# A change to a kernel

A Trainium2 kernel in raw Bass. Each change is traced through the code before it is run; then its result is given, and at the end why.

## The inputs

From the reference program:

~~~python
kernel_name = 'mk_flamingo_gated_d1_seqx_r2_6286e2'
~~~

The reference program's inputs, by name, type and shape:

~~~text
x: float32 [8, 224, 512]
ctx_768: float32 [8, 750, 384]
g_xattn: float32 [1]
g_ffn: float32 [1]
L0_xattn_Wq: float32 [512, 1024]
L0_xattn_Wk: float32 [384, 1024]
L0_xattn_Wv: float32 [384, 1024]
L0_xattn_Wo: float32 [1024, 512]
L0_xattn_bo: float32 [512]
L0_ffn_fast_b: float32 [16, 16]
L0_ffn_w_fc: float32 [2048, 512]
L0_ffn_w_proj: float32 [512, 2048]
L0_ffn_u: float32 [2048, 16]
L0_ffn_v: float32 [16, 512]
L0_ffn_gate: float32 []
~~~

## The kernel

This version passes the check below. Parts that the changes do not touch are left out, as marked.

~~~python
from contextlib import ExitStack
import numpy as np
import concourse.bass as bass
from concourse import mybir
F32 = mybir.dt.float32
F16 = mybir.dt.float16
BF16 = mybir.dt.bfloat16
I32 = mybir.dt.int32
ALU = mybir.AluOpType
ACT = mybir.ActivationFunctionType
AX = mybir.AxisListType
ABSMAX = bass.bass_isa.ReduceOp.absmax
P = 128
B, NQ, D = 8, 224, 512
NK, DC = 750, 384
H, DH, HID, R = 16, 64, 2048, 16
INNER = H * DH
T = B * NQ
QT = NQ // 2
KT, NKT = 125, NK // 125
KH = NK // 2
GH = H // 2
DCH, CCH, ICH, HCH = D // P, DC // P, INNER // P, HID // P
TT, ST = 2 * NQ, 4
SUB = TT // ST
NTILES = T // TT
# ... lines 27 to 30 left out
X_EXP = 11
# ... lines 32 to 34 left out
def pow2_scale(v, own, amax, field, scale, inverse, exponent_sum=268):
# ... lines 36 to 38 left out
    own(v.tensor_scalar(scale.bitcast(I32), field, 23, None, ALU.logical_shift_left))
    own(v.tensor_scalar(field, field, -1.0, 254.0, ALU.mult, ALU.add))
    own(v.tensor_scalar(inverse.bitcast(I32), field, 23, None, ALU.logical_shift_left))
POW2_STEPS = 6
class Own:
    def __init__(self, eng, sem, start=0):
        self.eng, self.sem, self.start, self.n = eng, sem, start, 0
    def __call__(self, instruction):
        self.n += 1
# ... lines 48 to 54 stand in the diff
        last = v.bn_aggr(mean_var[:, s, :], stats[:, s, :])
    own(last)
    var, sq = work[:, 0, :], work[:, 1, :]
    y = y_bits.bitcast(F32)
    v.tensor_scalar(work[:, 2, :], mean_var[:, :, 0], -1.0, None, ALU.mult)
    own(v.tensor_scalar(var, mean_var[:, :, 1], EPS, None, ALU.add))
    own(v.tensor_scalar(y_bits, var.bitcast(I32), 1, None, ALU.logical_shift_right))
    own(v.tensor_scalar(y_bits, y_bits, -1.0, float(INV_SQRT_MAGIC), ALU.mult, ALU.add))
    for step in range(3):
        own(v.tensor_tensor(sq, y, y, ALU.mult))
        own(v.tensor_tensor(sq, sq, var, ALU.mult))
        own(v.tensor_scalar(sq, sq, -0.5, 1.5, ALU.mult, ALU.add))
        last = v.tensor_tensor(y, y, sq, ALU.mult)
        if step < 2:
            own(last)
    return last
NORM_STEPS = 5 + 11
def normalise_rows(eng, x, work, y_bits, out, subtiles):
    for s in subtiles:
        last = eng.tensor_scalar(out[:, s, :], x[:, s, :], work[:, 2, s:s + 1], y_bits.bitcast(F32)[:, s:s + 1],
                                 ALU.add, ALU.mult)
    return last
def flamingo_block(nc, x, ctx_t, g_xattn, g_ffn, wq, wk, wv, wo, bo, fast_b_t, w_fc, w_proj, u, v_low, gate, out):
    x_tiles = x.rearrange("(i s p) d -> i p s d", s=ST, p=SUB)
# ... lines 79 to 82 left out
    with ExitStack() as keep:
        def sb(name, shape, dt, ctx=keep):
            return ctx.enter_context(nc.sbuf_tensor(name, shape, dt))
        def sem(name, ctx=keep):
            return ctx.enter_context(nc.semaphore(name))
        ps = keep.enter_context(nc.psum_tensor("ps", [P, 8, 512], F32))
# ... lines 89 to 95 left out
        bo_bc = sb("bo_bc", [P, D], F32)
# ... lines 97 to 104 left out
        wo_s = sb("wo_s", [P, 2, ICH, D], F16)
# ... lines 106 to 109 left out
        attn_scale = sb("attn_scale", [P, B], F32)
        st_ctx = keep.enter_context(ExitStack())
        stage_b = sb("stage_b", [P, ICH * D], F32, st_ctx)
        ctx32 = stage_b[:, 0:CCH * NK].rearrange("p (c k) -> p c k", c=CCH)
        ctx_s = sb("ctx_s", [P, 2, CCH, NK], F16, st_ctx)
# ... lines 115 to 121 left out
        with ExitStack() as c:
# ... lines 123 to 145 left out
            xn = sb("xn", [SUB, ST, D], F32, c)
            stats = sb("q_stats", [SUB, ST, 6], F32, c)
            mean_var = sb("q_mean_var", [SUB, ST, 2], F32, c)
            work = sb("q_work", [SUB, 3, ST], F32, c)
            y_bits = sb("q_y", [SUB, ST], I32, c)
            xT = sb("xT", [P, 2, DCH, TT], F16, c)
            QO, ROW_BUFS, WQ_CUTS = 3, 4, 4
            ROWS_AT = [0, 1, 0, 1, 2, 3, 0, 1]
            q_out = sb("q_out", [P, QO, 2, TT], F16, c)
            s_x, s_normed, s_own = sem("x_in", c), sem("x_normed", c), sem("dve_own", c)
            s_factors = sem("row_factors_ready", c)
            s_full, s_high, s_free = sem("q_full", c), sem("q_high", c), sem("q_free", c)
# ... lines 158 to 171 left out
            w32 = {"wq": stage_a[:], "wk": stage_b[:, 0:CCH * INNER], "wv": stage_a[:, 0:CCH * INNER],
                   "wo": stage_b[:], "fb": fb32[:].rearrange("p c n -> p (c n)"), "ctx": stage_b[:, 0:CCH * NK]}
            halves = {n: (t[:, 0].rearrange("p c n -> p (c n)"), t[:, 1].rearrange("p c n -> p (c n)"))
                      for n, t in (("wq", wq_s), ("wk", wk_s), ("wv", wv_s), ("wo", wo_s), ("fb", fb_s), ("ctx", ctx_s))}
            scales = {n: (amax[:, k:k + 1], amax_all[:, k:k + 1], field[:, k:k + 1], w_scale[:, k:k + 1],
                          w_inv[:, k:k + 1]) for k, n in enumerate(W)}
            scales["ctx"] = (c_amax[:], c_all[:], c_field[:], c_scale[:], c_inv[:])
            USES, RING = DCH + ICH, 4
# ... lines 180 to 189 stand in the diff
            for g, spots in enumerate(([4, 5, 6, 8, 9], [8, 9, 10, 12, 13], [11, 12, 13, 15, 16], [14, 16, 17, 18, 19],
                                       [18, 19, 20, 22, 22], [21, 22, 24, 25, 26], [24, 25, 26, 28, 29],
                                       [27, 28, 29, 30, 31])):
                for spot, step in zip(spots, ("sum", "sign", "tern", "turn", "copy")):
                    beside.setdefault(spot, []).append(f"g{g}.{step}")
            for spot, step in ((31, "u.turn"), (31, "u.copy"), (31, "last")):
                beside.setdefault(spot, []).append(step)
            parts = [("norm", 0), ("apply", 0), ("side", "wq.max"), ("side", "wq.scale")]
            parts += [("use", n) for n in range(DCH)]
            parts += [("side", "wq.high"), ("side", "wq.cut")]
# ... lines 200 to 208 stand in the diff
                cols = slice(k * INNER // WQ_CUTS, (k + 1) * INNER // WQ_CUTS)
                return wq_s[:, 0, :, cols], wq_s[:, 1, :, cols], stage_a[:].rearrange("p (c n) -> p c n", c=DCH)[:, :, cols]
# ... lines 211 to 215 left out
            def _(sp):
# ... lines 217 to 227 left out
                sp.dma_start(xt[:], x_tiles[0]).then_inc(s_x, 16)
# ... lines 229 to 231 left out
                for what, n in parts:
                    if what == "apply" and n + 1 < NTILES:
                        sp.wait_ge(s_normed, n + 1)
                        sp.dma_start(xt[:], x_tiles[n + 1]).then_inc(s_x, 16)
# ... lines 236 to 240 left out
                    elif n == "wo.load":
                        sp.wait_ge(s_cut["wk"], CCH)
                        load_w("wo", wo)
                    elif n == "rows.load":
                        sp.wait_ge(s_cut["wv"], CCH)
                        load_rows(4)
                        load_rows(5)
                    elif n == "ctx.load":
                        sp.wait_ge(s_cut["wo"], DCH)
# ... lines 250 to 256 left out
            def _(pool):
# ... lines 258 to 264 left out
                for n, first in ((1, R * Z_PART.index(1)), (2, R * Z_PART.index(2))):
                    g.affine_select(out=masks[:, n:n + 1], in_=masks[:, n:n + 1], compare_op=ALU.is_ge, fill=0.0,
                                    base=-first, pattern=[[0, 1]], channel_multiplier=1).then_inc(s_const, 1)
                cuts_made = {}
                for what, n in parts:
                    if what == "apply":
                        pool.wait_ge(s_factors, n + 1)
                        if n >= 1:
                            pool.wait_ge(s_full, USES * (n - 1) + DCH)
                        normalise_rows(g, xt, work, y_bits[:], xn, range(ST)).then_inc(s_normed, 1)
# ... lines 275 to 280 left out
                    elif does == "cut" and name in ("wk", "wv", "wo"):
                        k = cuts_made[name] = cuts_made.get(name, 0) + 1
                        cols = slice((k - 1) * INNER, k * INNER)
# ... lines 284 to 290 left out
            def _(act):
# ... lines 292 to 297 left out
                act.dma_start(bo_bc[:], bo.to_broadcast([P, D])).then_inc(s_bo, 16)
                def copy_turned(t):
                    act.wait_ge(s_tfull, t + 1)
                    bank = ps[:, 4 + t % RING, :]
# ... lines 302 to 312 left out
                    a.activation(dst, src, ACT.Copy).then_inc(s_tcopied, 1)
                def store(n):
                    tile, q = n // USES, n % USES - DCH
                    k = ICH * tile + q
                    act.wait_ge(s_free, n + 1)
                    act.dma_start(q_dram[tile, q], q_out[:, k % QO]).then_inc(s_stored[k % QO], 16)
                unstored = []
                for what, n in parts:
                    if what == "use":
                        act.wait_ge(s_full, n + 1)
                        src, m = ps[:, n % RING, 0:TT], n % USES
                        if m < DCH:
                            a.activation(xT[:, 0, m, :], src, ACT.Copy, scale=2.0 ** X_EXP).then_inc(s_high, 1)
                        else:
# ... lines 327 to 329 left out
                            a.activation(q_out[:, k % QO, 0, :], src, ACT.Copy, scale=2.0 ** Q_EXP).then_inc(s_high, 1)
# ... lines 331 to 341 left out
                    if n == "wq.high":
                        act.wait_ge(s_scale[name], 1)
                        for k in range(WQ_CUTS):
                            high, _, w = wq_block(k)
                            a.activation(high, w, ACT.Copy, scale=scales[name][3]).then_inc(s_hi[name], 1)
                    elif does == "high":
                        act.wait_ge(s_scale[name], 1)
                        a.activation(halves[name][0], w32[name], ACT.Copy, scale=scales[name][3]).then_inc(s_hi[name], 1)
                    elif does == "sum":
# ... lines 351 to 355 left out
                        if g < G_FC:
                            for j in range(4):
                                cols = slice(j * D, (j + 1) * D)
# ... lines 359 to 364 left out
                    elif does == "sign":
# ... lines 366 to 368 left out
                        if g < G_FC:
                            for j in range(4):
                                cols = slice(j * D, (j + 1) * D)
# ... lines 372 to 377 left out
                    elif does == "copy":
                        first = 2 * GROUPS if name == "u" else 2 * int(name[1])
# ... lines 380 to 385 left out
            def _(dve):
                v = nc.vector
                own = Own(dve, s_own)
                def side_part(n):
# ... lines 390 to 424 left out
                            own(v.tensor_copy(w32["fb"], ps[:, 4, :]))
# ... lines 426 to 429 left out
                    elif does == "scale":
                        _, all_max, f, scale, inverse = scales[name]
# ... lines 432 to 434 left out
                    elif n == "wq.cut":
                        for k in range(WQ_CUTS):
                            high, low, w = wq_block(k)
# ... lines 438 to 444 left out
                    elif does == "sign":
                        g = int(name[1])
                        dve.wait_ge(s_mag, g + 1)
                        if g < G_FC:
                            cols, scale, width = slice(4 * g, 4 * g + 4), fc_scale[:, 4 * g:4 * g + 4], D
                        else:
                            cols, scale, width = slice(HCH + g - G_FC, HCH + g - G_FC + 1), \
                                pj_scale[:, g - G_FC:g - G_FC + 1], HID
                        own(v.tensor_scalar(scale, mag[:, cols], 1.0 / width, 1e-5, ALU.mult, ALU.max))
                        v.tensor_scalar(thr[:, cols], scale, 0.5, None, ALU.mult).then_inc(s_thr, 1)
                    elif does == "tern":
# ... lines 456 to 460 left out
                        if g < G_FC:
                            for j in range(4):
                                cols = slice(j * D, (j + 1) * D)
# ... lines 464 to 489 left out
                for what, n in parts:
                    if what == "norm":
                        dve.wait_ge(s_x, 16 * (n + 1))
                        if n >= 1:
                            dve.wait_ge(s_normed, n)
                        for s in range(ST):
                            last = v.bn_stats(stats[:, s, :], xt[:, s, :])
                        row_factors(v, own, last, stats, mean_var, work, y_bits[:]).then_inc(s_factors, 1)
                    elif what == "use":
                        dve.wait_ge(s_high, n + 1)
# ... lines 500 to 502 left out
                        v.scalar_tensor_tensor(out=dst[:, 1, :], in0=ps[:, n % RING, 0:TT], scalar=2.0 ** exp,
                                               in1=dst[:, 0, :], op0=ALU.mult, op1=ALU.subtract).then_inc(s_free, 1)
# ... lines 505 to 507 left out
            def _(pe):
                def turn(t, square):
                    if t >= RING:
                        pe.wait_ge(s_tcopied, t - RING + 1)
# ... lines 512 to 515 left out
                for what, n in parts:
                    if what == "use":
                        i, m = n // USES, n % USES
                        bank = ps[:, n % RING, 0:TT]
                        if n >= RING:
                            pe.wait_ge(s_free, n - RING + 1)
                        if m < DCH:
                            pe.wait_ge(s_normed, i + 1)
# ... lines 524 to 526 left out
                            last.then_inc(s_full, 1)
                            continue
                        q = m - DCH
                        if q == 0:
                            pe.wait_ge(s_free, n)
                        if i == 0:
                            pe.wait_ge(s_cut["wq"], q * WQ_CUTS // ICH + 1)
# ... lines 534 to 539 left out
                        last.then_inc(s_full, 1)
# ... lines 541 to 552 left out
                    elif what == "side" and n.endswith("turn"):
                        g = int(n[1])
                        if g == 0:
                            pe.wait_ge(s_amax["fb"], 1)
                        pe.wait_ge(s_tern, g + 1)
                        for k in range(2):
                            def square(m, bank):
# ... lines 560 to 563 left out
                                return nc.tensor.transpose(bank.bitcast(F16)[:, m * P:(m + 1) * P],
                                                           tern[:, col:col + P], ident16[:])
                            turn(2 * g + k, square)
                    elif n == "last":
                        pe.wait_ge(s_diag, 1)
                        pe.wait_ge(s_tcopied, 2 * GROUPS + 2)
                        for j in range(DCH):
                            last = nc.tensor.matmul(ps[:, 4, j * P:(j + 1) * P], ones[:], diag[:, j, :], start=True,
# ... lines 572 to 578 stand in the diff
                    src = o_dram.rearrange("a (i b) (c p) t -> i b a p c t", b=2, p=P)[i, b, half]
                    sp.dma_start(o_s[:, half, :, b * NQ:(b + 1) * NQ], src).then_inc(s_o_in, 16)
        with ExitStack() as c:
            keys = sb("keys", [P, 2, GH, NK], F16, c)
            vals = sb("vals", [KT, 2, NKT, GH, 2, DH], F16, c)
            q_dup = sb("q_dup", [P, 2, 2, GH, NQ], F16, c)
# ... lines 585 to 588 left out
            o_t = sb("o_t", [P, 2, 2, GH // 2, NQ], F16, c)
            row_max = sb("row_max", [QT, 2], F32, c)
            bias = sb("bias", [QT, 2], F32, c)
            row_sum = sb("row_sum", [QT, 2], F32, c)
# ... lines 593 to 601 stand in the diff
            s_scores, s_rowmax, s_bias = sem("scores_full", c), sem("row_max_done", c), sem("bias_ready", c)
            s_exp, s_inv, s_probs = sem("exp_done", c), sem("row_inv_ready", c), sem("probs_ready", c)
            s_full, s_high, s_free = sem("work_full", c), sem("work_high", c), sem("work_free", c)
            s_keys, s_vals = sem("keys_ready", c), sem("vals_ready", c)
# ... lines 606 to 615 stand in the diff
            def steps(fill):
                out = []
                for h in range(GH):
# ... lines 619 to 624 stand in the diff
            block = c.enter_context(nc.Block())
            def use_base(i, par):
                return FIRST_USES + 2 * USES_GROUP * i + USES_GROUP * par
            def for_groups(eng, group):
                with eng.Fori(0, B // 2 - 1) as pair:
# ... lines 630 to 635 left out
            def load_q(sp, tile, which, par):
                for half in range(2):
                    for rows in range(2):
                        src = q_dram.rearrange("i (g c) (m d) a (s t) -> i s g a d c m t", g=2, d=DH, s=2)[tile, which, par, half]
                        dst = q_dup[rows * DH:(rows + 1) * DH, par, half, :, :].rearrange("d (c m) t -> d c m t", m=2)
                        for m in range(2):
                            sp.dma_start(dst[:, :, m], src[:, :, m]).then_inc(s_q[par], 16)
            @block.sync
            def _(sp):
                for n in range(2):
                    sp.sem_inc(s_o[n], 32)
                load_q(sp, 0, 0, 0)
                load_q(sp, 0, 0, 1)
                sp.dma_start(ctx32[:], ctx_v[1]).then_inc(s_ctx, 16)
                def group(pair, buf, par, final):
                    i = 2 * pair + buf
                    if par == 1 and not isinstance(i, int):
                        sp.wait_ge(s_ctx_cut, i + 2)
                        sp.dma_start(ctx32[:], ctx_v[i + 2]).then_inc(s_ctx, 16)
                    if not final:
                        sp.wait_ge(s_scores, 2 * (2 * GH * i + GH * par + GH))
                        load_q(sp, pair + buf, 1 - buf, par)
                    if final and par == 1:
                        sp.wait_ge(s_full, use_base(i, par))
# ... lines 660 to 672 stand in the diff
                    pool.wait_ge(sem, value)
                    pool.sem_inc(s_pool_passed, 1)
                def reduce_ctx(b):
                    wait_counted(s_amax, b)
                    nc.gpsimd.partition_all_reduce(c_all[:], c_amax[:], P, ABSMAX).then_inc(s_all, 1)
                def normalise(head, par_h):
                    wait_counted(s_inv, head + 1)
                    for t in range(2):
                        nc.gpsimd.tensor_scalar(probs[:, par_h, t, :], probs[:, par_h, t, :], row_inv[:, t:t + 1],
                                                2.0 ** P_EXP, ALU.mult, ALU.mult).then_inc(s_probs, 1)
                def cut_outputs(i, par, c, use):
                    pair = 2 * PAIRS * i + PAIRS * par + c
                    wait_counted(s_free, use)
                    if c == 0:
                        wait_counted(s_o[par], 32 * i + 32)
# ... lines 688 to 693 left out
                pool.sem_inc(s_ocut, 2)
                normalise(0, 0)
                def group(pair, buf, par, final):
                    i = 2 * pair + buf
                    fill = not (final and par == 1)
                    for h in range(GH):
                        if fill or h < GH - 1:
# ... lines 701 to 706 stand in the diff
                for_groups(pool, group)
            @block.scalar
            def _(act):
                a = nc.scalar
                def exps(head, par_h, t):
                    act.wait_ge(s_bias, 2 * head + t + 1)
                    a.activation(probs[:, par_h, t, :].rearrange("p (n k) -> p n k", n=2), ps[0:QT, 2 * t:2 * t + 2, 0:KH],
                                 ACT.Exp, bias=bias[:, t:t + 1], scale=score_scale[0:QT, 0:1],
                                 accum_out=row_sum[:, t:t + 1]).then_inc(s_exp, 1)
# ... lines 716 to 722 stand in the diff
                        for hh in range(2):
                            last = a.activation(keys[0:DH, par, 2 * (n // 2) + hh, (n % 2) * KH:(n % 2 + 1) * KH],
                                                bank[hh * DH:(hh + 1) * DH, 0:KH], ACT.Copy, scale=2.0 ** KV_EXP)
                        last.then_inc(s_high, 1)
                    elif kind == "V":
                        a.activation(vals[:, par, n, :, 0, :], bank[0:KT, :].rearrange("p (h d) -> p h d", d=DH),
                                     ACT.Copy, scale=2.0 ** KV_EXP).then_inc(s_high, 1)
                    else:
                        a.activation(o_low[:], bank[DH:P, 0:NQ], ACT.Copy, scale=2.0 ** -P_EXP).then_inc(s_high, 1)
                def cut_ctx(b, part, buf):
                    if part == 0:
                        act.wait_ge(s_ctx_scale, b)
                    a.activation(ctx_buf[buf][:, 0, part], ctx32[:, part], ACT.Copy,
                                 scale=c_scale[:]).then_inc(s_ctx_high, 1)
                for use in range(FIRST_USES):
                    kind, n = ("K", use) if use < N_KU else ("V", use - N_KU)
# ... lines 739 to 741 left out
                def group(pair, buf, par, final):
                    i = 2 * pair + buf
                    fill = not (final and par == 1)
                    slot = FIRST_USES + USES_GROUP * par
# ... lines 746 to 755 left out
            def _(dve):
                v = nc.vector
                def maxima(head, t):
                    dve.wait_ge(s_scores, 2 * head + t + 1)
                    v.tensor_reduce(row_max[:, t:t + 1], ps[0:QT, 2 * t:2 * t + 2, 0:KH], AX.XY,
# ... lines 761 to 765 left out
                    dve.wait_ge(s_exp, 2 * head + 2)
                    v.reciprocal(row_inv[:], row_sum[:]).then_inc(s_inv, 1)
# ... lines 768 to 774 stand in the diff
                    elif kind == "K":
                        for hh in range(2):
                            cols = slice((n % 2) * KH, (n % 2 + 1) * KH)
                            head = 2 * (n // 2) + hh
                            last = v.scalar_tensor_tensor(
                                out=keys[DH:P, par, head, cols], in0=bank[hh * DH:(hh + 1) * DH, 0:KH],
                                scalar=2.0 ** KV_EXP, in1=keys[0:DH, par, head, cols], op0=ALU.mult, op1=ALU.subtract)
                        last.then_inc(s_free, 1)
                    elif kind == "V":
                        v.scalar_tensor_tensor(out=vals[:, par, n, :, 1, :],
                                               in0=bank[0:KT, :].rearrange("p (h d) -> p h d", d=DH),
                                               scalar=2.0 ** KV_EXP, in1=vals[:, par, n, :, 0, :],
                                               op0=ALU.mult, op1=ALU.subtract).then_inc(s_free, 1)
                    else:
                        rows = slice((h % 2) * DH, (h % 2 + 1) * DH)
                        v.scalar_tensor_tensor(out=o_sum[rows, (h // 2) % 2, :], in0=bank[0:DH, 0:NQ],
                                               scalar=2.0 ** -P_EXP, in1=o_low[:],
                                               op0=ALU.mult, op1=ALU.add).then_inc(s_free, 1)
# ... lines 793 to 796 left out
                def cut_ctx(b, part, buf):
                    dve.wait_ge(s_ctx_high, CCH * (b - 1) + part + 1)
                    cut = v.scalar_tensor_tensor(out=ctx_buf[buf][:, 1, part], in0=ctx32[:, part], scalar=c_scale[:],
                                                 in1=ctx_buf[buf][:, 0, part], op0=ALU.mult, op1=ALU.subtract)
                    if part == CCH - 1:
                        cut.then_inc(s_ctx_cut, 1)
                def amax_ctx(b, part):
                    if part == 0:
                        dve.wait_ge(s_ctx, 16 * b)
# ... lines 806 to 816 left out
                v.memset(bias[:], 0.0).then_inc(s_ctx_cut, 1)
                set_score_scale()
                set_attn_scale(0)
                for use in range(FIRST_USES):
                    kind, n = ("K", use) if use < N_KU else ("V", use - N_KU)
# ... lines 822 to 826 left out
                def group(pair, buf, par, final):
                    i = 2 * pair + buf
                    fill = not (final and par == 1)
                    slot = FIRST_USES + USES_GROUP * par
                    for n, (h, kind, which) in enumerate(steps(fill)):
                        head = 2 * GH * i + GH * par + h
                        more = fill or h < GH - 1
                        if kind == "T" and which == 0 and more:
                            if par == 1 and h == GH - 1:
# ... lines 836 to 838 left out
                                maxima(head + 1, t)
                        if kind == "A":
# ... lines 841 to 846 stand in the diff
                            if h in CTX_MAX:
                                amax_ctx(i + 1, CTX_MAX[h])
                            elif h == SCALE_STEP:
# ... lines 850 to 852 left out
                            elif h in CTX_CUT:
# ... lines 854 to 856 left out
            def _(pe):
                mm = nc.tensor.matmul
# ... lines 859 to 866 left out
                def project_keys(slot, n, par, buf):
                    bank = ps[:, 4 + slot % RING, 0:KH]
# ... lines 869 to 876 left out
                    last.then_inc(s_full, 1)
                def project_values(slot, n, par, buf):
                    bank = ps[0:KT, 4 + slot % RING, :]
# ... lines 880 to 886 left out
                    last.then_inc(s_full, 1)
                for use in range(FIRST_USES):
                    if use >= RING:
                        pe.wait_ge(s_free, use - RING + 1)
# ... lines 891 to 894 left out
                pe.wait_ge(s_q[0], 128)
                pe.wait_ge(s_free, 2)
                for t in range(2):
                    scores(0, 0, 0, t, True)
                def group(pair, buf, par, final):
                    i = 2 * pair + buf
                    fill = not (final and par == 1)
                    slot = FIRST_USES + USES_GROUP * par
                    base = use_base(i, par)
                    k_use = {}
                    for n, (h, kind, which) in enumerate(steps(fill)):
                        head = 2 * GH * i + GH * par + h
                        use = base + n
                        if kind == "T" and which == 0:
# ... lines 909 to 911 left out
                            elif fill:
                                pe.wait_ge(s_free, base + k_use[1] + 1)
                                pe.wait_ge(s_q[1 - par], 128 * (i + 1 + par))
# ... lines 915 to 917 left out
                        if h == 0 and kind == "K" and par == 1:
                            pe.wait_ge(s_ctx_cut, i + 2)
                        pe.wait_ge(s_free, use - RING + 1)
                        if kind == "K":
                            k_use[which] = n
# ... lines 923 to 928 stand in the diff
                                for t in range(2):
                                    last_mm = nc.tensor.transpose(
                                        bank[0:KT, k * NQ + t * QT:k * NQ + (t + 1) * QT],
                                        probs[:, h % 2, t, (2 * which + k) * KT:(2 * which + k + 1) * KT],
                                        ident[0:QT, 0:QT])
                            last_mm.then_inc(s_full, 1)
                            t_use = n
                        else:
                            pe.wait_ge(s_free, base + t_use + 1)
                            k = 0
                            for kt in range(NKT):
                                for half in range(2):
                                    last_mm = mm(ps[:, 4 + (slot + n) % RING, 0:NQ],
                                                 vals[:, par, kt, h, :, :].rearrange("p a d -> p (a d)"),
                                                 probs_t[:, half, kt, :], start=(k == 0), stop=(k == 2 * NKT - 1))
                                    k += 1
# ... lines 945 to 954 stand in the diff
            SQN = 4
            sq = sb("sq", [P, SQN, TT], F32, c)
# ... lines 957 to 961 left out
            y_out = sb("y_out", [SUB, ST, D], F32, c)
            stats = sb("f_stats", [SUB, ST, 6], F32, c)
            mean_var = sb("f_mean_var", [SUB, ST, 2], F32, c)
            work = sb("f_work", [SUB, 3, ST], F32, c)
            y_bits = sb("f_y", [SUB, ST], I32, c)
            r_amax = sb("r_amax", [P, HCH], F32, c)
            r_amax1 = sb("r_amax1", [P, 1], F32, c)
            r_all = sb("r_all", [P, 1], F32, c)
# ... lines 970 to 977 stand in the diff
            s_fc, s_relu = sem("fc_full", c), sem("relu_done", c)
            s_ramax, s_rall, s_rscale = sem("r_amax_s", c), sem("r_all_s", c), sem("r_scale_s", c)
# ... lines 980 to 982 left out
            RING_A, RING_B, USES_A, Z_STEPS = 3, 4, 3 * ST, 6
            Z_LATE = 3
# ... lines 985 to 995 stand in the diff
                    tile(i, False)
# ... lines 997 to 1011 stand in the diff
                sp.wait_ge(s_y, 16 + 16 * NTILES)
            @block.gpsimd
            def _(pool):
                g = nc.gpsimd
                def wait_counted(sem, value):
                    pool.wait_ge(sem, value)
                    pool.sem_inc(s_pool_passed, 1)
                def add_bias(i):
                    wait_counted(s_x, 16 * (i + 1))
# ... lines 1021 to 1027 stand in the diff
                    wait_counted(s_yout, i + 1)
                    g.tensor_scalar(res[:], x1[:], 1.0, 1.0, ALU.mult, ALU.mult).then_inc(s_res, 1)
                    wait_counted(s_ramax, i + 1)
                    g.partition_all_reduce(r_all[:], r_amax1[:], P, ABSMAX).then_inc(s_rall, 1)
                    if not last:
                        add_bias(i + 1)
# ... lines 1034 to 1039 left out
            def _(act):
                a = nc.scalar
                def transposed(i):
                    for d in range(DCH):
                        turn, use = use_t(i, d)
                        act.wait_ge(s_full, use + 1)
                        a.activation(xT[:, 0, d, :], ps[:, turn % RING_A, 0:TT], ACT.Copy,
                                     scale=2.0 ** X_EXP).then_inc(s_thigh, 1)
                    act.wait_ge(s_zfull, i + 1)
                    a.activation(z32[:], ps[:, 7, 0:TT], ACT.Copy, scale=z_scale[:]).then_inc(s_z32, 1)
                transposed(0)
                act.sem_inc(s_relu, RING_B)
                def tile(i, last):
                    for j in range(HCH):
                        act.wait_ge(s_fc, HCH * i + j + 1)
                        a.activation(r[:, j, :], ps[:, 3 + j % RING_B, 0:TT], ACT.Relu,
                                     scale=relu_scale[:, j:j + 1]).then_inc(s_relu, 1)
                    act.wait_ge(s_rscale, i + 1)
                    for j in range(HCH):
                        act.wait_ge(s_rlow, HCH * i + j + 1)
                        a.activation(sq[:, j % SQN, :], r[:, j, :], ACT.Square, scale=g_scale[:]).then_inc(s_sq, 1)
# ... lines 1061 to 1063 left out
            @block.vector
            def _(dve):
                v = nc.vector
# ... lines 1067 to 1074 stand in the diff
                                           scalar=attn_scale[0:SUB, bass.ds(2 * i + s // 2, 1)],
                                           in1=xr[:, s, :], op0=ALU.mult, op1=ALU.add).then_inc(s_free, 1)
# ... lines 1077 to 1083 stand in the diff
                    for d in range(DCH):
                        turn, use = use_t(i, d)
                        dve.wait_ge(s_thigh, DCH * i + d + 1)
                        v.scalar_tensor_tensor(out=xT[:, 1, d, :], in0=ps[:, turn % RING_A, 0:TT], scalar=2.0 ** X_EXP,
                                               in1=xT[:, 0, d, :], op0=ALU.mult, op1=ALU.subtract).then_inc(s_free, 1)
                    own = Own(dve, s_own_z, Z_STEPS * i)
# ... lines 1090 to 1093 left out
                    own(v.tensor_tensor(z_rest[1][:], z_rest[0][:], z_part[1][:], ALU.subtract))
                    own(v.tensor_scalar(z_acc[:], z_part[0][:], masks[:, 0:1], None, ALU.mult))
                    own(v.scalar_tensor_tensor(out=z_acc[:], in0=z_part[1][:], scalar=masks[:, 1:2], in1=z_acc[:],
# ... lines 1097 to 1105 stand in the diff
                    for j in range(HCH):
                        dve.wait_ge(s_relu, HCH * i + j + 1 + RING_B)
                        peak = v.tensor_reduce(r_amax[:, j:j + 1], r[:, j, :], AX.X, ALU.max)
                    own = Own(dve, s_own_r, (1 + POW2_STEPS) * i)
# ... lines 1110 to 1122 left out
                    dve.wait_ge(s_res, i + 1)
                    dve.wait_ge(s_y, 16 * i + 16)
                    for s in range(ST):
                        turn, use = use_y(i, s, last)
                        dve.wait_ge(s_full, use + 1)
                        v.scalar_tensor_tensor(out=y_out[:, s, :], in0=ps[0:SUB, turn % RING_A, :], scalar=g_inv[0:SUB, :],
                                               in1=proj_bc[0:SUB, :], op0=ALU.mult, op1=ALU.mult).then_inc(s_free, 1)
                        dve.wait_ge(s_free, use + 1)
# ... lines 1131 to 1136 left out
            def _(pe):
                mm = nc.tensor.matmul
                def bank_a(turn_use):
                    turn, use = turn_use
                    if turn >= RING_A:
                        pe.wait_ge(s_free, use - RING_A + 1)
                    return ps[:, turn % RING_A, :]
                def project(i):
                    pe.wait_ge(s_o_in, 64 * (i + 1))
                    for s in range(ST):
                        bank = bank_a(use_o(i, s))
                        k = 0
                        for oh, wh in ((0, 0), (0, 1), (1, 0)):
                            for d in range(ICH):
                                last = mm(bank[0:SUB, :], o_s[:, oh, d, s * SUB:(s + 1) * SUB], wo_s[:, wh, d, :],
                                          start=(k == 0), stop=(k == 3 * ICH - 1))
                                k += 1
                        last.then_inc(s_full, 1)
                def transposes(i):
                    pe.wait_ge(s_normed, i + 1)
                    for d in range(DCH):
                        bank = bank_a(use_t(i, d))
# ... lines 1159 to 1161 left out
                        last.then_inc(s_full, 1)
# ... lines 1163 to 1166 left out
                    for wh, xh in ((0, 0), (1, 0), (0, 1)):
                        if xh == 1:
                            pe.wait_ge(s_free, use_t(i, DCH - 1)[1] + 1)
# ... lines 1170 to 1174 left out
                def hidden(i):
# ... lines 1176 to 1182 left out
                    def fast(j):
                        mm(bank_b(j), u_t[:, j * P:(j + 1) * P], z[:], start=False, stop=True).then_inc(s_fc, 1)
# ... lines 1185 to 1192 left out
                def result(i, last_tile):
                    for s in range(ST):
                        bank = bank_a(use_y(i, s, last_tile))
                        for j in range(HCH):
                            if s == 0:
                                pe.wait_ge(s_rlow, HCH * i + j + 1 + SQN)
                            for half in range(2):
# ... lines 1200 to 1206 stand in the diff
                    if not last:
                        project(i + 1)
# ... lines 1209 to 1240 left out
~~~

## The check

Each version is built for the chip and then run in the instruction-level simulator with its race detector on. The run must end, and the outputs must be finite and agree with the reference within bounds. A version can fail by a data race, a semaphore race, a deadlock, NaN or inf, wrong values, a read of memory that it has not written, or a refusal by the build. The simulator fills memory that was never written with NaN and refuses most reads of bytes that still belong to an earlier tile.

## Change 1, to the kernel above

~~~diff
--- before.py
+++ after.py
@@ -48,7 +48,8 @@
         instruction.then_inc(self.sem, 1)
         self.eng.wait_ge(self.sem, self.start + self.n)
 def row_factors(v, own, last, stats, mean_var, work, y_bits, passed=None):
-    own(last)
+    if last is not None:
+        own(last)
     if passed is not None:
         own.eng.sem_inc(passed, 1)
     for s in range(ST):
@@ -180,10 +181,10 @@
             GROUPS = 2 * DCH
             G_FC = HCH // 4
             beside = {
-                0: ["fb.copies"], 1: ["wk.max"], 2: ["wk.scale", "const"], 3: ["wk.high", "fb.make"],
+                0: ["norm", "fb.copies"], 1: ["wk.max"], 2: ["wk.scale", "const"], 3: ["wk.high", "fb.make"],
                 4: ["wk.cut", "wv.max"], 5: ["wk.cut", "fb.max"], 6: ["wk.cut", "wv.scale"],
-                8: ["fb.scale", "wv.high", "wv.cut", "wo.load"], 9: ["fb.high", "wv.cut"], 10: ["fb.cut", "wv.cut"],
-                12: ["rows.load"], 14: ["wo.max"], 16: ["wo.scale"], 17: ["wo.high"], 18: ["wo.cut"], 19: ["wo.cut"],
+                8: ["norm", "fb.scale", "wv.high", "wv.cut", "wo.load"], 9: ["fb.high", "wv.cut"], 10: ["fb.cut", "wv.cut"],
+                12: ["rows.load"], 14: ["wo.max"], 16: ["norm", "wo.scale"], 17: ["wo.high"], 18: ["wo.cut"], 19: ["wo.cut"],
                 20: ["wo.cut"], 21: ["wo.cut"], 23: ["ctx.load"], 26: ["ctx.max"], 27: ["ctx.scale"],
                 28: ["ctx.high"], 30: ["ctx.cut", "u.make"],
             }
@@ -200,9 +201,8 @@
             for i in range(NTILES):
                 for n in range(ICH):
                     parts.append(("use", USES * i + DCH + n))
-                    if n == 0 and i + 1 < NTILES:
-                        parts += [("norm", i + 1), ("apply", i + 1)]
-                    parts += [("side", w) for w in beside.get(ICH * i + n, [])]
+                    for step in beside.get(ICH * i + n, []):
+                        parts += [("norm", i + 1), ("apply", i + 1)] if step == "norm" else [("side", step)]
                 if i + 1 < NTILES:
                     parts += [("use", USES * (i + 1) + d) for d in range(DCH)]
             def wq_block(k):
@@ -572,7 +572,11 @@
                                                     stop=True)
                         last.then_inc(s_bc, 1)
         o_s = kv_w[:].rearrange("p w a c n -> p (w a c n)")[:, 0:2 * ICH * TT].rearrange("p (a c t) -> p a c t", a=2, t=TT)
-        s_o_in = sem("o_in")
+        xr = stage_b[0:SUB, 0:ST * D].rearrange("p (s d) -> p s d", s=ST)
+        x1 = stage_b[0:SUB, ST * D:2 * ST * D].rearrange("p (s d) -> p s d", s=ST)
+        xn = ctx_s[0:SUB].rearrange("p a c k -> p (a c k)")[:, 0:2 * ST * D].bitcast(F32).rearrange("p (s d) -> p s d", s=ST)
+        s_o_in, s_x, s_xb, s_normed = sem("o_in"), sem("xr_in"), sem("x_plus_bias"), sem("x1_normed")
+        s_o = [sem(f"o_stored{n}") for n in range(2)]
         def load_o(sp, i):
             for half in range(2):
                 for b in range(2):
@@ -593,9 +597,13 @@
             row_inv = sb("row_inv", [QT, 2], F32, c)
             score_scale = sb("score_scale", [P, 2], F32, c)
             c_peaks = sb("c_peaks", [P, CCH], F32, c)
+            stats = sb("a_stats", [SUB, ST, 6], F32, c)
+            mean_var = sb("a_mean_var", [SUB, ST, 2], F32, c)
+            work = sb("a_work", [SUB, 3, ST], F32, c)
+            y_bits = sb("a_y", [SUB, ST], I32, c)
             ctx_s1 = sb("ctx_s1", [P, 2, CCH, NK], F16, c)
             ctx_buf = [ctx_s, ctx_s1]
-            s_ctx, s_q, s_o = sem("ctx_in", c), [sem(f"q_in{n}", c) for n in range(2)], [sem(f"o_stored{n}", c) for n in range(2)]
+            s_ctx, s_q = sem("ctx_in", c), [sem(f"q_in{n}", c) for n in range(2)]
             s_amax, s_all = sem("ctx_amax", c), sem("ctx_amax_all", c)
             s_own, s_ctx_scale, s_ctx_high = sem("dve_own4", c), sem("ctx_scale", c), sem("ctx_high", c)
             s_ctx_cut, s_peaks = sem("ctx_cut", c), sem("ctx_peaks", c)
@@ -606,10 +614,13 @@
             s_set = sem("score_scale_set", c)
             s_ohigh = sem("o_high", c)
             s_pool_passed, s_ocut = sem("pool_passed", c), sem("o_cut", c)
+            s_own_n, s_x1 = sem("dve_own_first_norm", c), sem("x1_half", c)
             RING = 4
             K_UNITS = [[n] for n in range(GH)]
             V_UNITS = [[0], [1], [2], [], [3], [4], [5], []]
             CTX_MAX, SCALE_STEP, CTX_CUT = {0: 0, 1: 1, 2: 2}, 3, {4: 0, 5: 1, 6: 2}
+            O_UNITS = [[], [0], [1], [2], [3], [4, 5], [6, 7], []]
+            NORM_STEP = GH - 1
             N_KU, N_VU = GH, NKT
             PAIRS = GH // 2
             FIRST_USES = N_KU + N_VU
@@ -619,6 +630,8 @@
                     out += [(h, "T", g) for g in range(3)]
                     if fill:
                         out += [(h, "K", n) for n in K_UNITS[h]] + [(h, "V", n) for n in V_UNITS[h]]
+                    else:
+                        out += [(h, "O", n) for n in O_UNITS[h]]
                     out.append((h, "A", 0))
                 return out
             USES_GROUP = len(steps(True))
@@ -660,13 +673,14 @@
                         for n in range(2):
                             sp.wait_ge(s_o[n], 32 + 32 * (i + 1 - n))
                         load_o(sp, 0)
+                    if final and par == 0:
+                        sp.wait_ge(s_ctx_cut, B)
+                        sp.dma_start(xr, x_tiles[0]).then_inc(s_x, 16)
                     sp.wait_ge(s_ocut, PAIRS * (2 * i + par + 1) + 2)
                     for half in range(2):
                         dst = o_dram.rearrange("a b (g c p) t -> b g a p c t", g=2, p=P)[i, par, half]
                         sp.dma_start(dst, o_t[:, par, half]).then_inc(s_o[par], 16)
                 for_groups(sp, group)
-                for n in range(2):
-                    sp.wait_ge(s_o[n], 32 + 32 * B)
             @block.gpsimd
             def _(pool):
                 def wait_counted(sem, value):
@@ -701,6 +715,11 @@
                             normalise(2 * GH * i + GH * par + h + 1, (h + 1) % 2)
                         if par == 0 and h == len(CTX_MAX) - 1 and not final:
                             reduce_ctx(i + 1)
+                        if not fill and h == 1:
+                            pool.wait_ge(s_x, 16)
+                            for s in range(ST):
+                                last = nc.gpsimd.tensor_tensor(xr[:, s, :], xr[:, s, :], bo_bc[0:SUB, :], ALU.add)
+                            last.then_inc(s_xb, 1)
                         if h % 2 == 1:
                             of_head = [n for n, (hh, kind, _) in enumerate(steps(fill)) if hh == h and kind == "A"][0]
                             cut_outputs(i, par, h // 2, use_base(i, par) + of_head + 1)
@@ -716,7 +735,9 @@
                 def high(use, slot, kind, n, par):
                     bank = ps[:, 4 + slot % RING, :]
                     act.wait_ge(s_full, use + 1)
-                    if kind == "T":
+                    if kind == "O":
+                        act.sem_inc(s_high, 1)
+                    elif kind == "T":
                         a.activation(probs_t[:, 0, 2 * n:2 * n + 2, :], bank[0:KT, 0:2 * NQ].rearrange("p (c q) -> p c q", c=2),
                                      ACT.Copy).then_inc(s_high, 1)
                     elif kind == "K":
@@ -768,7 +789,13 @@
                 def low(use, slot, kind, n, par, h, opar):
                     bank = ps[:, 4 + slot % RING, :]
                     dve.wait_ge(s_high, use + 1)
-                    if kind == "T":
+                    if kind == "O":
+                        s, cols = n // 2, slice(n % 2 * D // 2, (n % 2 + 1) * D // 2)
+                        dve.wait_ge(s_xb, 1)
+                        v.scalar_tensor_tensor(out=x1[:, s, cols], in0=bank[0:SUB, 0:D // 2],
+                                               scalar=attn_scale[0:SUB, s // 2:s // 2 + 1], in1=xr[:, s, cols],
+                                               op0=ALU.mult, op1=ALU.add).then_inc(s_free, 1)
+                    elif kind == "T":
                         v.tensor_tensor(probs_t[:, 1, 2 * n:2 * n + 2, :],
                                         bank[0:KT, 0:2 * NQ].rearrange("p (c q) -> p c q", c=2),
                                         probs_t[:, 0, 2 * n:2 * n + 2, :], ALU.subtract).then_inc(s_free, 1)
@@ -841,6 +868,14 @@
                             if h % 2 == 0:
                                 dve.wait_ge(s_ocut, 2 * PAIRS * i + PAIRS * par + h // 2 + 1)
                         low(use_base(i, par) + n, slot + n, kind, which, 1 - par, h, par)
+                        if kind == "O" and which % 2 == 1:
+                            dve.wait_ge(s_free, use_base(i, par) + n + 1)
+                            v.bn_stats(stats[:, which // 2, :], x1[:, which // 2, :]).then_inc(s_x1, 1)
+                        if kind == "A" and not fill and h == NORM_STEP:
+                            dve.wait_ge(s_x1, ST)
+                            own = Own(dve, s_own_n)
+                            own(row_factors(v, own, None, stats, mean_var, work, y_bits[:]))
+                            normalise_rows(v, x1, work, y_bits[:], xn, range(ST)).then_inc(s_normed, 1)
                         if kind == "T" and which == 2 and more:
                             inverses(head + 1)
                         if kind == "T" and which == 2 and par == 0 and not final:
@@ -923,6 +958,18 @@
                             project_keys(slot + n, which, 1 - par, (buf + par) % 2)
                         elif kind == "V":
                             project_values(slot + n, which, 1 - par, (buf + par) % 2)
+                        elif kind == "O":
+                            if which == 0:
+                                pe.wait_ge(s_o_in, 64)
+                            s, cols = which // 2, slice(which % 2 * D // 2, (which % 2 + 1) * D // 2)
+                            k = 0
+                            for oh, wh in ((0, 0), (0, 1), (1, 0)):
+                                for d in range(ICH):
+                                    last_mm = mm(ps[0:SUB, 4 + (slot + n) % RING, 0:D // 2],
+                                                 o_s[:, oh, d, s * SUB:(s + 1) * SUB], wo_s[:, wh, d, cols],
+                                                 start=(k == 0), stop=(k == 3 * ICH - 1))
+                                    k += 1
+                            last_mm.then_inc(s_full, 1)
                         elif kind == "T":
                             bank = ps[:, 4 + (slot + n) % RING, :]
                             for k in range(2):
@@ -945,10 +992,7 @@
                             last_mm.then_inc(s_full, 1)
                 for_groups(pe, group)
         with ExitStack() as c:
-            xr = sb("xr", [SUB, ST, D], F32, c)
-            x1 = sb("x1", [SUB, ST, D], F32, c)
             res = sb("res", [SUB, ST, D], F32, c)
-            xn = sb("xn2", [SUB, ST, D], F32, c)
             xT = sb("xT2", [P, 2, DCH, TT], F16, c)
             r = sb("r", [P, HCH, TT], F32, c)
             r_s = r[:].bitcast(F16).rearrange("p j (a t) -> p j a t", a=2)
@@ -970,8 +1014,7 @@
             fld = sb("fld", [P, 1], I32, c)
             g_scale = sb("g_scale", [P, 1], F32, c)
             g_inv = sb("g_inv", [P, 1], F32, c)
-            s_x, s_y = sem("xr_in", c), sem("y_stored", c)
-            s_xb, s_res, s_normed = sem("x_plus_bias", c), sem("res_kept", c), sem("x1_normed", c)
+            s_y, s_res = sem("y_stored", c), sem("res_kept", c)
             s_own_t, s_own_z, s_own_r = sem("dve_own_norm", c), sem("dve_own_z", c), sem("dve_own_r", c)
             s_full, s_free, s_thigh = sem("a_full", c), sem("a_free", c), sem("t_high", c)
             s_zfull, s_z32, s_zready = sem("z_full", c), sem("z32_ready", c), sem("z_ready", c)
@@ -985,11 +1028,11 @@
             RESIDUAL_FROM = 5
             block = c.enter_context(nc.Block())
             def use_o(i, n):
-                return (n, n) if isinstance(i, int) and i == 0 else (2 * ST + n, 2 * ST + USES_A * (i - 1) + n)
+                return (ST + n, ST + USES_A * (i - 1) + n)
             def use_t(i, n):
-                return (ST + n, ST + n) if isinstance(i, int) and i == 0 else (4 * ST + n, 4 * ST + USES_A * (i - 1) + n)
+                return (n, n) if isinstance(i, int) and i == 0 else (3 * ST + n, 3 * ST + USES_A * (i - 1) + n)
             def use_y(i, n, last):
-                first = 2 * ST if last else 3 * ST
+                first = ST if last else 2 * ST
                 return (first + n, first + USES_A * i + n)
             def for_tiles(eng, tile):
                 with eng.Fori(0, NTILES - 1) as i:
@@ -997,15 +1040,14 @@
                 tile(NTILES - 1, True)
             @block.sync
             def _(sp):
-                def load_x(i):
-                    sp.dma_start(xr[:], x_tiles[i]).then_inc(s_x, 16)
-                load_x(0)
+                for n in range(2):
+                    sp.wait_ge(s_o[n], 32 + 32 * B)
                 sp.sem_inc(s_y, 16)
                 def tile(i, last):
                     if not last:
                         sp.wait_ge(s_normed, i + 1)
                         load_o(sp, i + 1)
-                        load_x(i + 1)
+                        sp.dma_start(xr, x_tiles[i + 1]).then_inc(s_x, 16)
                     sp.wait_ge(s_yout, i + 2)
                     sp.dma_start(out_tiles[i], y_out[:]).then_inc(s_y, 16)
                 for_tiles(sp, tile)
@@ -1021,7 +1063,6 @@
                     for s in range(ST):
                         last = g.tensor_tensor(xr[:, s, :], xr[:, s, :], bo_bc[0:SUB, :], ALU.add)
                     last.then_inc(s_xb, 1)
-                add_bias(0)
                 pool.sem_inc(s_rlow, SQN)
                 def tile(i, last):
                     wait_counted(s_normed, i + 1)
@@ -1067,8 +1108,7 @@
                 def residual(i, s):
                     if s == 0:
                         dve.wait_ge(s_xb, i + 1)
-                        if not (isinstance(i, int) and i == 0):
-                            dve.wait_ge(s_res, i)
+                        dve.wait_ge(s_res, i)
                     turn, use = use_o(i, s)
                     dve.wait_ge(s_full, use + 1)
                     v.scalar_tensor_tensor(out=x1[:, s, :], in0=ps[0:SUB, turn % RING_A, :],
@@ -1077,7 +1117,7 @@
                     dve.wait_ge(s_free, use + 1)
                     return v.bn_stats(stats[:, s, :], x1[:, s, :])
                 def normalise(i, last):
-                    own = Own(dve, s_own_t, (NORM_STEPS + 1) * i)
+                    own = Own(dve, s_own_t, (NORM_STEPS + 1) * (i - 1))
                     own(row_factors(v, own, last, stats, mean_var, work, y_bits[:], s_norm_passed))
                     normalise_rows(v, x1, work, y_bits[:], xn, range(ST)).then_inc(s_normed, 1)
                 def transposed(i):
@@ -1097,9 +1137,6 @@
                                                op0=ALU.mult, op1=ALU.add))
                     v.scalar_tensor_tensor(out=z[:], in0=z_rest[1][:], scalar=masks[:, 2:3], in1=z_acc[:],
                                            op0=ALU.mult, op1=ALU.add).then_inc(s_zready, 1)
-                for s in range(ST):
-                    last_stats = residual(0, s)
-                normalise(0, last_stats)
                 transposed(0)
                 v.memset(r_amax1[:], 0.0).then_inc(s_yout, 1)
                 def tile(i, last):
@@ -1200,7 +1237,6 @@
                                 last = mm(bank[0:SUB, :], r_s[:, j, half, s * SUB:(s + 1) * SUB], proj_t[:, j, :],
                                           start=(j == 0 and half == 0), stop=(j == HCH - 1 and half == 1))
                         last.then_inc(s_full, 1)
-                project(0)
                 transposes(0)
                 def tile(i, last):
                     hidden(i)
~~~

### Trace

1. Hunks in order.
- `row_factors`: `own(last)` is skipped when `last` is None.
- `beside` and `parts`: "norm" becomes an entry at spots 0, 8 and 16.
- Shared section: `xr` and `x1` become views of `stage_b`, and `xn` a view of `ctx_s`. `s_x`, `s_xb`, `s_normed` and `s_o` are now kept.
- Attention scope: small `stats`, `mean_var`, `work`, `y_bits`; semaphores `s_own_n`, `s_x1`; `O_UNITS`; kind "O" in `steps(False)`.
- SP: `xr` load in the final par 0 group. The closing `s_o` waits move to the next block.
- Pool: bias add at h == 1. ACT: "O" gives `act.sem_inc(s_high, 1)`. DVE: O low, `bn_stats`, normalise. PE: O matmuls into banks 4 to 7.
- FFN: tile 0's project, residual and normalise removed; `use_*` and `s_own_t` shifted.

2. Does `parts` change? ICH = 8, so spots 0, 8, 16 are n == 0 of i = 0, 1, 2, and "norm" stands first in each list. Before, n == 0 with i + 1 < 4 gave the same positions. The list is identical.

3. Sizes of the views. `stage_b` is [128, 4096] F32; `xr` takes 0:2048 and `x1` 2048:4096. `ctx_s` flattens to 4500 F16; 4096 of them bitcast to 2048 F32 = 4*512. All fit.

4. Does the `xr` load overwrite a live `ctx32` (columns 0:2250)? SP waits `s_ctx_cut` >= 8. The memset gives 1 and contexts 1 to 7 give one each, so 8 means context 7's last DVE cut is done, and that cut waits for ACT's through `s_ctx_high`. Context 7 is cut during i = 6, so the wait at i = 7 is reachable. `x1`'s 202 shared columns are covered too.

5. Is `ctx_s` live when `xn` is written? Projections use buffer `(buf + par) % 2`: i = 6 par 1 and i = 7 par 0 both give 1, `ctx_s1`. `ctx_s` was last read at i = 6 par 0, long before, through the `s_full`, `s_high` chain. Closed.

6. O operands. `load_o(sp, 0)` gives 4 * 16 = 64 on `s_o_in`, and PE waits 64 at unit 0. The load follows `s_full >= use_base(7, 1)`, so `kv_w`, under `o_s`, has no reader left. Its `s_o[0] >= 288` needs the par 0 store, whose Pool cut does not depend on O. `bo_bc` and `wo_s` come from the first block.

7. Does Pool's add deadlock with DVE? At h = 1 Pool runs normalise for head 2, which needs `inverses(head + 1)`; DVE issues that at T2, before O0's `s_xb` wait. Then the add, then `s_xb`. No cycle.

8. Do O counts agree? O units 0 to 7 run at h = 1 to 6; each adds one to `s_full`, `s_high` and `s_free`, and `of_head` uses the same `steps(fill)`. After odd units DVE waits `s_free >= base + n + 1`, so both halves are written before `bn_stats`. `s_x1` reaches 4 by h = 6, and normalise at h = 7 waits for 4. With `last` None the statistics are still waited for, through `s_x1`.

9. Removed waits on `s_o`: the final stores read `o_t`, whose scope closes before the FFN's SP waits. Can FFN writes land on it? Printed attention tensors before `o_t` are keys 24000, vals 24576, q_dup 14336 bytes, then four unprinted tensors including `probs` and `probs_t`. FFN's `res`, `xT`, `r`, `sq`, `y_out` are 8192 + 7168 + 28672 + 7168 + 8192 = 59392, plus unprinted z tensors. With stack placement the FFN probably ends below `o_t`, but lines 585 to 588 and 957 to 961 are left out. This stays an open risk, not a finding.

10. FFN counts. t(0) = 0–3, o(1) = 4–7, y(0) = 8–11, t(1) = 12–15. At the end t(3) = 36–39 and y(3) = 4 + 36 = 40. Turn and use differ by multiples of 12, so banks mod 3 agree. `s_own_t` starts at 17 * (i − 1), zero for i = 1, matching 16 + 1 steps each. Tile 0's `s_normed` value 1 now comes from attention, so `transposes(0)` proceeds. `s_norm_passed` rises one fewer time; no printed line waits on it, and lines that could are left out.

11. The ACT side of O. `high` does `act.wait_ge(s_full, use + 1)` and then `act.sem_inc(s_high, 1)`. At h = 1 the use before it is T2, whose increment rides on `a.activation(probs_t[...]).then_inc(s_high, 1)`. Call T2's use k and O0's k + 1. DVE's T2 low waits `s_high >= k + 1` and then reads both bank and `probs_t` high half.

12. Can O0's increment supply that value while T2's copy is still running? The Trainium skill's PSUM page says sequencer-only instructions such as semaphore operations wait only for earlier instructions to be dispatched, so an increment there is not a completion signal. ACT's FIFO orders activations among themselves, not this one.

13. Does some wait force T2's copy to finish first? `s_full >= k + 2` comes from O0's matmuls. PE before them waits `s_free >= use - RING + 1` = k − 2, which covers uses through k − 3, A of h = 0, and not T2. `s_o_in` says nothing of T2. An exps call between would wait on `s_bias`, which comes from the next head's maxima, issued at T0. So printed lines leave the copy and the `sem_inc` unordered. The 24 matmuls of 256 columns make it unlikely in time, but time is not an order.

14. Is there precedent? The other `sem_inc` calls raise a semaphore before its first engine increment (`s_relu`, `s_rlow`, `s_ocut`, `s_o`, `s_y`), or raise one with only sequencer increments in view (`s_pool_passed`, `s_norm_passed`). Here alone a sequencer increment follows an in-flight engine increment of the same semaphore. The pattern recurs at every h from 1 to 6: the O after T2 shares it, and in the double units O5 and O7 are likewise not held behind T2, since their `s_free` waits stop at T0.

15. Weighing. Layout, counts and FFN shift close. The `o_t` lifetime is possible but needs an overlap that sizes make unlikely. The `s_high` increment is present on every schedule as an unordered pair meeting one DVE wait, and a detector that follows increments would meet it first, at h = 1 of the last group. The doubt is whether the simulator treats `sem_inc` as ordered behind ACT's earlier instruction. The forecast is a semaphore race.

Verdict before the run: it fails with a semaphore race (chance of passing: 45 in 100).

### Result

The version failed with a semaphore race.

~~~text
SemaphoreRace: Activation (I-4298) increments semaphore 198:work_high from 711 to 712 and is not ordered after DVE (I-6579)'s wait for it >= 709, which can be met by Activation (I-4288) (incremented it to 709) and also by this update: on hardware the wait may pass after either.
~~~

## Trying a fix

Steps 11 to 13 found it: 712 is O0's `act.sem_inc(s_high, 1)` at h = 1, and 709 is T0's copy there. The repair must order each O increment behind every earlier copy, while keeping one `s_high` count per use.

~~~diff
--- before.py
+++ after.py
@@ -737,4 +737,5 @@
                     act.wait_ge(s_full, use + 1)
                     if kind == "O":
+                        act.wait_ge(s_high, use)
                         act.sem_inc(s_high, 1)
                     elif kind == "T":
~~~

At O0 `use` is 711, so ACT raises `s_high` to 712 only after all 711 earlier increments, T0 to T2 included; O5 and O7 find the count already there. Those copies stand earlier in ACT's stream, so no cycle arises and no count moves. The risks left are faults the race hid: the lifetime of `o_t`, or a left-out use of `s_norm_passed`. Chance of passing: 76 in 100.

The patched version passed the check.

The pass confirms that the added wait puts each O increment behind the copies before it; the patched version was not run on a chip. This cures the fault and keeps every count. ACT queues nothing further until those copies end. PE could instead wait `pe.wait_ge(s_free, base + t_use + 1)` before the O matmuls, as before "A"; that was not run.

## Why change 1 failed

The PSUM page of the Trainium skill states the rule: a sequencer instruction waits only for dispatch of earlier ones, so its increment is no completion signal. An increment that could meet a wait which did not count it must come after that wait or after the increments it counted. Before the change, each increment of `s_high` printed in `high` rode on an ACT copy, in FIFO order.

By that rule a chip could read stale `probs_t` values, left by the previous head; this was not run on a chip.

The trace in hindsight. The forecast of a semaphore race was right. Steps 11 to 13 decided it: the bare increment, the dispatch rule, and the `s_free` wait reaching only A of h = 0.

The trace worked the pair on T2's wait alone. Step 15's "one DVE wait" is too narrow: the same increment endangers the waits for T0 and T1 as well, since step 13's bound leaves out all three.

Step 9 rested on left-out lines, and its "four unprinted tensors" was a guess. The patched version keeps that storage and the moved `s_o` waits, so its pass settles the doubt for the simulator. Step 10's doubt over `s_norm_passed` is settled the same way. The message answers step 15's question: `sem_inc` is not counted as ordered behind the completion of earlier ACT work.

To carry over. When a new step keeps a shared count going with a bare `sem_inc` after engine instructions that increment the same semaphore, check, for each wait that it could meet and that does not count it, that it is ordered after that wait or after the increments which the wait counts.
